# A change to a kernel

A Trainium2 kernel in raw Bass. Each change is traced through the code before it is run; then its result is given, and at the end why.

## The inputs

The reference program's inputs, by name, type and shape:

~~~text
x: float32 [4, 256, 256]
fside_BxSxS_0: float32 [4, 256, 256]
cond_512: float32 [4, 64]
L0_cond_w: float32 [256]
L0_cond_u: float32 [256]
L0_attn_W: float32 [256, 256]
L0_attn_g1: float32 [16]
L0_attn_g2: float32 [16]
L0_attn_g3: float32 [16]
L0_cond2_w: float32 [256]
L0_cond2_u: float32 [256]
L0_ffn_weight: bfloat16 [256, 256]
L0_ffn_bias: bfloat16 [256]
L1_cond_w: float32 [256]
L1_cond_u: float32 [256]
L1_attn_w_q: float32 [256, 256]
L1_attn_w_k: float32 [256, 256]
L1_attn_w_v: float32 [256, 256]
L1_attn_w_o: float32 [256, 256]
L1_cond2_w: float32 [256]
L1_cond2_u: float32 [256]
L1_ffn_w1: float32 [1024, 256]
L1_ffn_w2: float32 [256, 1024]
~~~

## The kernel

This version passes the check below. Parts that the changes do not touch are left out, as marked.

~~~python
from contextlib import ExitStack
import numpy as np
import concourse.bass as bass
from concourse import mybir
ALU = mybir.AluOpType
ACT = mybir.ActivationFunctionType
AX = mybir.AxisListType.X
F32 = mybir.dt.float32
BF16 = mybir.dt.bfloat16
F16 = mybir.dt.float16
UP = 1024.0
FP8 = mybir.dt.float8e4
P = 128
B, T, C = 4, 256, 256
HALF = C // P
TT = T // P
SEG = HALF * T
N = B * SEG
H, D = 16, 16
SLOT = 32
CH = 4
PAIRS = H // 2
LAYERS = 4
# ... lines 24 to 50 left out
def build(nc, xT_d, kT_d, vec_d, cond_d, gains_d, gcol_d, attn0_d, attn0p_d, ffn0_d, bias0_d, attn1_d, w1_d, w2_d,
          ident_d, rope_d, out_d):
    ctx = ExitStack()
    with ctx:
        def sb(name, shape, dt=F32):
            return ctx.enter_context(nc.sbuf_tensor(name, shape, dt))
        S = {n: ctx.enter_context(nc.semaphore(n)) for n in LOADS + STEPS}
        xT = sb("xT", [P, N])
        kT = sb("kT", [P, N])
        sg = sb("sg", [P, N])
        ek = sb("ek", [P, N])
        ekv = sb("ekv", [P, N])
        G = [sb(f"G{l}", [P, N]) for l in range(LAYERS)]
        RING = 3
        DT = [sb(f"DT{i}", [P, SEG + 8]) for i in range(2)]
        mid = sb("mid", [P, 2, 2, SEG])
        fwd = sb("fwd", [P, RING, 2, SEG])
        bwd = sb("bwd", [P, 2, 2, SEG])
# ... lines 69 to 77 left out
        ident = sb("ident", [P, P])
# ... lines 79 to 88 left out
        gv = sb("gv", [P, 1])
        escale = sb("escale", [P, 1])
        w0 = sb("w0", [P, 2, HALF, C])
        w0p = sb("w0p", [P, HALF, C])
# ... lines 93 to 96 left out
        kpf = sb("kp", [P, 2 * 2 * TT * H * SLOT])
        kp = kpf[:].rearrange("p (n r s) -> p n r s", n=2, s=SLOT)
        WIDE = 3 * D
        kv = kpf[:, 0:2 * TT * H * WIDE].rearrange("p (n r s) -> p n r s", n=2, s=WIDE)
        TP = [sb(f"TP{i}", [P, CH, T]) for i in range(4)]
        E = sb("E", [P, 6, 2, 2 * T])
        vt = sb("vt", [P, 3, TT * H, 2 * D])
# ... lines 104 to 106 left out
        yB = sb("yB", [P, HALF, T])
        wq = sb("wq", [P, 2, HID * HALF], BF16)
        ytok = sb("ytok", [P, TT, C])
        yT = sb("yT", [P, HALF, T])
# ... lines 111 to 123 left out
        kT1 = [TP[0], TP[1], TP[2]]
# ... lines 125 to 127 left out
        kTb = [bfv[:, 2], bfv[:, 3]]
        rot1 = [G[1][:, i * SEG:(i + 1) * SEG].rearrange("p (h d) -> p h d", d=D) for i in range(2)]
        rot2 = [G[1][:, (2 + i) * SEG:(3 + i) * SEG].rearrange("p (h d) -> p h d", d=D) for i in range(2)]
        w1a = G[0][:, :].rearrange("p (h n c) -> p h n c", h=HALF, n=4)
        otile = ek[:, 0:2 * C].rearrange("p (i c) -> p i c", i=2)
        xq8 = E[:, 0, 0, :].bitcast(FP8)
        y8 = E[:, 1, :, :].rearrange("p r c -> p (r c)").bitcast(BF16).rearrange("p (b c) -> p b c", b=B)
        w1f = G[3][:, :]
        w2f = wide[:, 0:HALF * HID]
        w1q = wq[:, 0]
# ... lines 138 to 149 stand in the diff
        PM = ctx.enter_context(nc.psum_tensor("PM", [P, 2, 512], F32))
        PO = ctx.enter_context(nc.psum_tensor("PO", [P, 2, 512], F32))
        def seg(b, lo=0, n=SEG):
            return slice(b * SEG + lo, b * SEG + lo + n)
# ... lines 154 to 169 stand in the diff
        def steps0(p, part, lag):
            return [n for n in range(RAMP, BEFORE) if PART_AT[n, part] + lag == p]
        def steps1(p, i, lag=0):
            return [n for n, at in LATE.items() if at[i] + lag == p]
        def prep(p, lag):
# ... lines 175 to 181 stand in the diff
        TURN_AT = (19, 21, 27, 29, 35, 36, 40, 41)
        DOWN_AT = (20, 22, 28, 30, 36, 37, 41, 42)
        PROJ_AT = (13, 21, 29, 35)
        ROWS_AT = (15, 23, 31, 37)
# ... lines 186 to 192 stand in the diff
            return [t for t, at in enumerate(table) if at == p]
        def again_at(p):
            q, odd = divmod(p + 2, 2)
            return [] if odd or not 0 <= q < B * CH else [divmod(q, CH)]
        def turny_at(p):
            return [b for b in range(B) if PAIRS * (b + 1) + 2 == p]
# ... lines 199 to 214 left out
        def _(sp):
            sp.dma_start(cond[:], cond_d.partition_broadcast(P)).then_inc(S["ld_cond"], 16)
            sp.dma_start(kT[:, seg(0)], kT_d[:, seg(0)]).then_inc(S["ld_k0"], 16)
            sp.dma_start(vec[:], vec_d).then_inc(S["ld_vec"], 16)
            for b in range(2):
                sp.dma_start(xT[:, seg(b)], xT_d[:, seg(b)]).then_inc(S[f"ld_x{b}"], 16)
            sp.dma_start(gcol[:], gcol_d).then_inc(S["ld_gcol"], 16)
            sp.dma_start(gains[:], gains_d.partition_broadcast(P)).then_inc(S["ld_gains"], 16)
            sp.dma_start(kT[:, seg(1)], kT_d[:, seg(1)]).then_inc(S["ld_k1"], 16)
            for b in range(2, B):
                sp.dma_start(xT[:, seg(b)], xT_d[:, seg(b)]).then_inc(S[f"ld_x{b}"], 16)
            sp.dma_start(w0[:], attn0_d).then_inc(S["ld_attn0"], 16)
            sp.dma_start(ident[:], ident_d).then_inc(S["ld_ident"], 16)
            for b in range(2, B):
                sp.dma_start(kT[:, seg(b)], kT_d[:, seg(b)]).then_inc(S[f"ld_k{b}"], 16)
# ... lines 230 to 233 left out
            sp.dma_start(w0p[:], attn0p_d).then_inc(S["ld_attn0p"], 16)
# ... lines 235 to 243 left out
        def _(pool):
# ... lines 245 to 285 left out
            for u in range(TT):
                at = D + 1 + u
# ... lines 288 to 311 left out
        def _(act):
# ... lines 313 to 325 left out
            def prepare(n):
                l, b, r = wkv_at(n)
                if n == 2:
                    act.wait_ge(S["num_early"], 1)
                elif n > 2:
                    act.wait_ge(S[f"mid_added{n % 2}"], added(n - 2))
                for h in range(HALF):
                    nc.scalar.activation(mid[:, n % 2, 0, h * T:(h + 1) * T], kT[:, seg(b, h * T, T)], ACT.Exp,
                                         bias=vec[:, 1, l, h:h + 1]).then_inc(S["prep_done"], 1)
                if n == 0:
                    act.wait_ge(S["decay_ready"], 1 + LAYERS)
                if n >= 2:
                    act.wait_ge(S["scan_done"], 4 * (n - 1))
                nc.scalar.activation(DT[n % 2][:, 0:SEG].rearrange("p (h t) -> p h t", t=T)[:, :, 1:T],
                                     dec[:, l, b, :, None].broadcast_to([P, HALF, T - 1]),
                                     ACT.Copy).then_inc(S["prep_done"], 1)
# ... lines 342 to 369 left out
            def square0(b):
# ... lines 371 to 373 left out
                nc.scalar.activation(sq, PM[:, 0, :], ACT.Square).then_inc(S["sq0_done"], 1)
# ... lines 375 to 386 left out
            def weight_round(n):
                act.wait_ge(S["wscale_done"], 1)
                w = (w1f, w2f)[n]
                nc.scalar.activation(w, w, ACT.Copy, scale=wsc[:, 4 + n:5 + n],
                                     bias=ROUND).then_inc(S["wround_done"], 1)
            def kT_copy(b, k):
                act.wait_ge(S["ktr0_done"], HALF * b + k + 1)
                if b >= 2:
                    act.wait_ge(S["qk0_done"], PAIRS * (b - 2) + 4 * k + 4)
                rows = PM[:, k, :].rearrange("p (c t) -> p c t", t=T)
                nc.scalar.activation(khigh[b % 2][:, 2 * k:2 * k + 2], rows, ACT.Copy).then_inc(S["kT0_done"], 1)
                nc.scalar.activation(qhigh[b % 2][:, 2 * k:2 * k + 2], rows, ACT.Copy,
                                     scale=gq[:]).then_inc(S["kT0_done"], 1)
            def yT_copy(b, turned, used, done, scale=1.0):
                act.wait_ge(S[turned], b + 1)
                if b >= 1:
                    act.wait_ge(S[used], b)
                nc.scalar.activation(yT[:], PM[:, 1, :].rearrange("p (h t) -> p h t", h=HALF),
                                     ACT.Copy, scale=scale).then_inc(S[done], 1)
            def rows_copy(q, bank, ready, used, done):
# ... lines 407 to 409 left out
                nc.scalar.activation(yc[:, q % 2], PO[:, bank, 0:T], ACT.Copy).then_inc(S[done], 1)
            def turned_copy(o):
                act.wait_ge(S["pv2_done"], 2 * o + 2)
                if o >= 2:
                    act.wait_ge(S["out0_done"], o // 2)
                nc.scalar.activation(yB[:, o % 2], PO[:, 1, (o % 2) * T:(o % 2 + 1) * T],
                                     ACT.Copy, scale=gv[:]).then_inc(S["bc_done"], 1)
# ... lines 417 to 423 left out
            for p in range(SLOTS0):
                b, j = divmod(p, PAIRS)
                if p < B * PAIRS:
                    act.wait_ge(S["qk0_done"], p + 1)
                    if p >= 6:
                        act.wait_ge(S["pv2_done"], (p - 6) // 2 + 1)
                    nc.scalar.activation(E[:, p % 6], PS[:, 2 * (p % 2):2 * (p % 2) + 2, :], ACT.Exp,
# ... lines 431 to 448 stand in the diff
                for n in steps0(p, 4, 3):
# ... lines 450 to 461 stand in the diff
                nc.scalar.activation(y8[:, b], PS[:, b, :], ACT.Copy, scale=sc8[:, 5:6]).then_inc(S["y8_done"], 1)
                if b >= 1:
                    tanh(2, b - 1)
            tanh(2, B - 1)
            def hqT_copy(t):
# ... lines 467 to 469 left out
                nc.scalar.activation(hqT[t % 2], PO[:, 1, :].bitcast(BF16), ACT.Copy,
                                     bias=-128.0).then_inc(S["po1_free"], 1)
            def square(t):
# ... lines 473 to 475 left out
                nc.scalar.activation(hsq[t % 2], hrelu[t % 2], ACT.Square).then_inc(S["sqr_done"], 1)
            def tanh_rows(b):
                act.wait_ge(S["out1_done"], b + 1)
                nc.scalar.activation(sg[:, seg(b)], PM[:, 1, :], ACT.Tanh, scale=0.5).then_inc(S["tanh_done"], 1)
                nc.scalar.activation(x3tok[b], PM[:, 1, :].rearrange("p (u c) -> p u c", u=TT),
                                     ACT.Copy).then_inc(S["x3_done"], 1)
            def g3_copy(b):
                act.wait_ge(S["g3tr_done"], b + 1)
                nc.scalar.activation(G[3][:, seg(b)], PM[:, 0, :], ACT.Copy).then_inc(S["g3_done"], 1)
            def yT1_copy(b):
# ... lines 486 to 488 left out
                nc.scalar.activation(yT[:], PO[:, 1, :].rearrange("p (h t) -> p h t", h=HALF),
                                     ACT.Copy).then_inc(S["po1_free"], 1)
            def again_copy(b, c):
                act.wait_ge(S["qre_done"], CH * b + c + 1)
                if b >= 2:
                    act.wait_ge(S["s1_done"], 2 * PAIRS * (b - 1))
                nc.scalar.activation(qT1[b % 2][:, c, :], PO[:, 1, 0:T], ACT.Copy).then_inc(S["po1_free"], 1)
            def v1_copy(b):
                act.wait_ge(S["vproj_done"], b + 1)
# ... lines 498 to 504 stand in the diff
                if b >= 2:
                    act.wait_ge(S["mx_mm_done"], PAIRS * (b - 1))
                nc.scalar.activation(qTb[b % 2], PM[:].rearrange("p k (c t) -> p (k c) t", t=T),
                                     ACT.Copy).then_inc(S["qTb_done"], 1)
            def kT1_copy(b):
                act.wait_ge(S["ktr_done"], b + 1)
                if b >= 3:
# ... lines 512 to 520 stand in the diff
                if 0 <= p < B * PAIRS:
                    if p >= 4:
                        act.wait_ge(S["pv1_done"], (p - 4) // 2 + 1)
                    for i in range(2):
                        act.wait_ge(S["s1_done"], 2 * p + i + 1)
                        nc.scalar.activation(E[:, p % 4, i, 0:384], PS[:, i, 0:384], ACT.Exp,
# ... lines 527 to 543 left out
                for bb in tiles(PROJ_AT, p):
                    tanh_rows(bb)
                for t in tiles(HID_AT, p):
                    square(t)
                for n in steps1(p, 0, -1):
                    prepare(n)
                if p == -PAIRS:
                    prepare(BEFORE + 1)
                for n in steps1(p, 3):
                    nc.scalar.preload_act_table_set("natural_log_exp_and_others")
                    if n == BEFORE + 1:
                        wkv(BEFORE)
                    wkv(n)
        @block.vector
        def _(dve):
# ... lines 559 to 563 left out
            def gate(n):
                l, b, r = wkv_at(n)
                dve.wait_ge(S["rec_done"], n + 1)
                if n == 0:
                    dve.wait_ge(S["num_early"], 1)
                nc.vector.scalar_tensor_tensor(G[l][:, seg(b)], fwd[:, r, 0], 1e8, fwd[:, r, 1], ALU.min,
                                               ALU.mult).then_inc(S["gate_ready"], 1)
            def inputs(n):
                l, b, r = wkv_at(n)
                if l == 0:
                    dve.wait_ge(S["ek_raw"], b + 1)
                    dve.wait_ge(S["decay_ready"], 1)
                    link(nc.vector.tensor_scalar(ek[:, seg(b)], ek[:, seg(b)], EXP30, None, ALU.min))
                    nc.vector.scalar_tensor_tensor(ekv[:, seg(b)], kT[:, seg(b)], fb[:, b:b + 1], ek[:, seg(b)],
                                                   ALU.mult, ALU.mult).then_inc(S["ekv_done"], 1)
                dve.wait_ge(S["prep_done"], 3 * n + 2)
                nc.vector.tensor_scalar(mid[:, n % 2, 0], mid[:, n % 2, 0], EXP30, None,
                                        ALU.min).then_inc(S["m_done"], 1)
                dve.wait_ge(S["m_done"], n + 1)
                nc.vector.scalar_tensor_tensor(mid[:, n % 2, 1], kT[:, seg(b)], fb[:, b:b + 1], mid[:, n % 2, 0],
                                               ALU.mult, ALU.mult).then_inc(S["mv_done"], 1)
            def ahead(n, i):
                l, b, r = wkv_at(n)
                dve.wait_ge(S["prep_done"], 3 * n + 3)
                dve.wait_ge(S["ekv_done"], b + 1)
                if n >= RING:
                    dve.wait_ge(S["gate_ready"], n + 1 - RING)
                src = (ek, ekv)[i]
                nc.vector.tensor_tensor_scan(fwd[:, r, i], DT[n % 2][:, 0:SEG], src[:, seg(b)], 0.0, ALU.mult,
                                             ALU.add).then_inc(S["scan_done"], 1)
            def behind(n, i):
                l, b, r = wkv_at(n)
                if n >= 3:
                    dve.wait_ge(S[f"back_added{n % 2}"], added(n - 2))
                src = (ek, ekv)[i]
                nc.vector.tensor_tensor_scan(bwd[:, n % 2, i, 0:SEG - 1][:, ::-1], src[:, seg(b, 1, SEG - 1)][:, ::-1],
                                             DT[n % 2][:, 1:SEG][:, ::-1], 0.0, ALU.add,
                                             ALU.mult).then_inc(S["scan_done"], 1)
            def summed(n, i, done):
# ... lines 603 to 606 left out
                nc.vector.tensor_tensor(fwd[:, n, i], fwd[:, n, i], mid[:, n, i], ALU.add).then_inc(S[done], 1)
            def gated(s, b):
                dve.wait_ge(S["tanh_done"], B * s + b + 1)
                dve.wait_ge(S["gate_ready"], B * s + b + 1)
                nc.vector.scalar_tensor_tensor(sg[:, seg(b)], sg[:, seg(b)], 1.0, G[s][:, seg(b)], ALU.add,
                                               ALU.mult).then_inc(S["a_done"], 1)
# ... lines 613 to 616 left out
            def normed(b):
                dve.wait_ge(S["rs0_done"], 2 * b + 2)
                if b >= 2:
                    dve.wait_ge(S["ktr0_done"], HALF * (b - 1))
                    dve.wait_ge(S["pv0_done"], CH * (b - 1))
# ... lines 622 to 627 left out
            def low_parts(b, k):
                dve.wait_ge(S["kT0_done"], 2 * (HALF * b + k) + 2)
                rows, cs = PM[:, k, :].rearrange("p (c t) -> p c t", t=T), slice(2 * k, 2 * k + 2)
# ... lines 631 to 634 left out
            def residual(done, n, s, b):
                dve.wait_ge(S[done], n)
                nc.vector.tensor_tensor(xT[:, seg(b)], PM[:, 1, :], xT[:, seg(b)], ALU.add).then_inc(S["x_done"], 1)
# ... lines 638 to 658 left out
            nc.vector.tensor_scalar(gv[:], gcol[:, 3:4], 1 / UP, None, ALU.mult).then_inc(S["gains_done"], 1)
            inputs(1)
            sums0(0)
            ahead(1, 0)
            normed(0)
            ahead(1, 1)
            behind(1, 0)
            behind(1, 1)
            low_parts(0, 0)
            low_parts(0, 1)
            def links(q):
                b, c = divmod(q, CH)
                rows = PO[:, 0, T:2 * T].rearrange("p (u g e) -> p u g e", u=TT, g=4)
# ... lines 672 to 677 stand in the diff
                    dve.wait_ge(S["pv2_done"], q - 1)
                src = kv[:, b % 2].rearrange("p (v h) e -> p v h e", v=TT)[:, :, 4 * c:4 * c + 4, 0:D]
# ... lines 680 to 690 stand in the diff
                                             ALU.max))
                link(nc.vector.reciprocal(wsc[:, 4:6], wsc[:, 2:4]))
                link(nc.vector.tensor_reduce(sc8[:, 2:3], PO[:, 1, P:2 * P], AX, ALU.max))
                link(nc.vector.tensor_scalar(sc8[:, 2:3], sc8[:, 2:3], EPS_Q8, None, ALU.max))
                link(nc.vector.reciprocal(sc8[:, 6:7], sc8[:, 2:3]))
                nc.vector.tensor_scalar(w8q[:], w8[:], sc8[:, 6:7], None, ALU.mult,
                                        saturate=False).then_inc(S["wscale_done"], 1)
            def weight_ternary(n):
                w, q = ((w1f, w1q), (w2f, w2q))[n]
                dve.wait_ge(S["wround_done"], n + 1)
                link(nc.vector.tensor_scalar(q, w, -ROUND, 1.0, ALU.add, ALU.min))
                nc.vector.tensor_scalar(q, q, -1.0, None, ALU.max).then_inc(S["wq_done"], 1)
# ... lines 703 to 705 left out
            for p in range(SLOTS0):
                b, j = divmod(p, PAIRS)
                for bb in prep(p, 4):
                    normed(bb)
                for i, (n, part) in enumerate(parts(p)):
                    if part == 0:
                        inputs(n)
                    elif part <= 2:
                        ahead(n, part - 1)
                    else:
# ... lines 716 to 736 stand in the diff
                if p == 0:
                    dve.wait_ge(S["ld_ffn0"], 32)
                    nc.vector.tensor_reduce(sc8[:, 0:1], w8[:].rearrange("p h c -> p (h c)"), AX, ALU.max,
                                            apply_absolute_value=True).then_inc(S["w8max_done"], 1)
# ... lines 741 to 763 stand in the diff
            nc.vector.tensor_tensor(sc8[:, 5:6], sc8[:, 2:3], sc8[:, 3:4], ALU.mult)
            link(nc.vector.reciprocal(sc8[:, 7:8], sc8[:, 3:4]))
# ... lines 766 to 772 stand in the diff
                    link(nc.vector.tensor_scalar(y8[:, b, h * T:(h + 1) * T], y8[:, b, h * T:(h + 1) * T],
                                                 bias8[:, h:h + 1], None, ALU.add))
# ... lines 775 to 781 stand in the diff
                dve.wait_ge(S["qkproj_done"], TT * b + u + 1)
                if b >= 1:
                    dve.wait_ge(S["qkp_done"], 2 * (TT * (b - 1) + u + 1))
                rows = 2 * H
                first = nc.vector.tensor_tensor(rot1[u], ps, rope[:, u, 0, None, :].broadcast_to([P, rows, D]), ALU.mult)
                sines = rope[:, u, 1, :].rearrange("p (a e) -> p a e", a=2)
                nc.vector.tensor_tensor(rot2[u].rearrange("p h (a e) -> p h a e", a=2), swapped,
                                        sines[:, None].broadcast_to([P, rows, 2, D // 2]),
                                        ALU.mult).then_inc(S["rope_done"], 1)
                link(first)
                if b == 0:
                    dve.wait_ge(S["rope_done"], u + 1)
                    dst = kp[:, 0].rearrange("p (n u h) s -> p n u h s", n=2, u=TT)[:, :, u, :, 0:D]
                    nc.vector.tensor_tensor(dst, rot1[u].rearrange("p (n h) d -> p n h d", n=2),
                                            rot2[u].rearrange("p (n h) d -> p n h d", n=2),
                                            ALU.add).then_inc(S["qkp_done"], 2)
            def negmax(n):
                b, j = divmod(n, PAIRS)
                dve.wait_ge(S["mx_mm_done"], n + 1)
                if j == 0:
                    dve.wait_ge(S["qtr_done"], b + 1)
                for u, (lo, hi) in enumerate(((0, P), (P, 3 * P))):
                    at0 = max_bank(n)
                    nc.vector.tensor_reduce(kp[:, b % 2, u * H + 2 * j:u * H + 2 * j + 2, D], PS[:, at0:at0 + 2, lo:hi], AX,
                                            ALU.max, negate=True).then_inc(S["negmax_done"], 1)
            def heads_out(q):
                b, c = divmod(q, CH)
                rows = PO[:, 0, T:2 * T].rearrange("p (u g e) -> p u g e", u=TT, g=4)
# ... lines 810 to 813 left out
                nc.vector.tensor_tensor(ytok[:, :, c * 64:(c + 1) * 64].rearrange("p u (g d) -> p u g d", g=4),
                                        rows[:, :, :, 0:D],
                                        rrec[:, q % 4].rearrange("p g u -> p u g")[:, :, :, None]
                                        .broadcast_to([P, TT, 4, D]), ALU.mult).then_inc(S["y1_done"], 1)
            def gated_rows(b):
                dve.wait_ge(S["tanh_done"], 3 * B + b + 1)
                dve.wait_ge(S["g3_done"], b + 1)
                nc.vector.scalar_tensor_tensor(sg[:, seg(b)], sg[:, seg(b)], 1.0, G[3][:, seg(b)], ALU.add,
                                               ALU.mult).then_inc(S["a_done"], 1)
# ... lines 823 to 839 left out
            def xqT_copy(b):
                dve.wait_ge(S["xqtr_done"], b + 1)
                nc.vector.tensor_copy(xqT[b].rearrange("p u k t -> p (u k t)"),
                                      PO[:, 1, 0:SEG // 2].bitcast(BF16)).then_inc(S["po1_free"], 1)
# ... lines 844 to 867 left out
            def final(t):
# ... lines 869 to 873 left out
                nc.vector.scalar_tensor_tensor(otile[:, t % 2], PO[:, 1 if t < 4 else 0, 0:C], fs[:, b, 11, u:u + 1], x3tok[b][:, u],
                                               ALU.mult, ALU.add).then_inc(S["res_done"], 1)
            for p in SLOTS1:
# ... lines 877 to 893 left out
                for bb in tiles(ROWS_AT, p):
                    quantise(bb)
# ... lines 896 to 901 stand in the diff
                    if n == BEFORE + 1:
                        gate(BEFORE)
                    gate(n)
                for n in steps1(p, 0):
                    inputs(n)
                for n in steps1(p, 1):
                    ahead(n, 0)
                for n in steps1(p, 1, 1):
                    ahead(n, 1)
# ... lines 911 to 915 left out
        def _(pe):
# ... lines 917 to 927 left out
            def turn0(b, k):
# ... lines 929 to 932 left out
                for c in (2 * k, 2 * k + 1):
                    for u in range(TT):
                        at = (c % 2) * T + u * P
# ... lines 936 to 940 left out
            def turn(b, first, done, wait):
                for s, n in wait:
                    pe.wait_ge(S[s], n)
                for c in range(CH):
                    for u in range(TT):
                        src = kp[:, b % 2, first + u * H + 4 * c:first + u * H + 4 * c + 4, :]
                        at = (c % 2) * T + u * P
                        ins = nc.tensor.transpose(PM[:, c // 2, at:at + P], src.rearrange("p g s -> p (g s)"), ident[:])
                ins.then_inc(S[done], 1)
# ... lines 950 to 964 left out
            def values0(q):
                b, c = divmod(q, CH)
                pe.wait_ge(S["e0_done"], 2 * q + 2)
                if q == 0:
                    pe.wait_ge(S["pads_set"], 2)
                else:
                    pe.wait_ge(S["y0_done"], q)
                for v in range(TT):
                    for g in range(4):
                        ins = nc.tensor.matmul(PO[SLOT * g:SLOT * (g + 1), 0, 0:T], kv[:, b % 2, v * H + 4 * c + g, D:WIDE],
                                               E[:, (2 * q + g // 2) % 6, g % 2, v * T:(v + 1) * T],
                                               start=(v == 0), stop=(v == TT - 1))
                ins.then_inc(S["pv0_done"], 1)
            def columns0(q):
                at = q // 2 % 2 * T
# ... lines 980 to 982 left out
                elif q % 2 == 0:
                    pe.wait_ge(S["bc_done"], q // 2)
                for v in range(TT):
                    for g in range(4):
                        ins = nc.tensor.matmul(PO[SLOT * g:SLOT * (g + 1), 1, at:at + T], vr[:, q % 2, v * 4 + g, :],
                                               E[:, (2 * q + g // 2) % 6, g % 2, v * T:(v + 1) * T],
                                               start=(q % 2 == 0 and v == 0), stop=(q % 2 == 1 and v == TT - 1),
                                               skip_group_check=True)
                ins.then_inc(S["pv2_done"], 1)
            def turn_rows(q, bank, ready, done):
# ... lines 993 to 996 left out
                ins.then_inc(S[done], 1)
            def turn_y(b, done, wait):
                for s, n in wait:
                    pe.wait_ge(S[s], n)
                for h in range(HALF):
                    for u in range(TT):
                        ins = nc.tensor.transpose(PM[:, 1, h * T + u * P:h * T + (u + 1) * P],
                                                  ytok[:, u, h * P:(h + 1) * P], ident[:])
                ins.then_inc(S[done], 1)
            def project_out(w, ready, n, done):
                pe.wait_ge(S[ready], n)
                for o in range(HALF):
                    for k in range(HALF):
# ... lines 1010 to 1028 stand in the diff
                turn0(0, k)
            for p in range(SLOTS0):
                b, j = divmod(p, PAIRS)
                if p < B * PAIRS:
# ... lines 1033 to 1053 stand in the diff
                    pe.wait_ge(S["w8max_done"], 1)
                    nc.tensor.matmul(PO[:, 1, P:2 * P], sc8[:, 0:1].broadcast_to([P, P]), ident[:],
                                     start=True, stop=True).then_inc(S["wsum_done"], 1)
            pe.wait_ge(S["xmax_done"], 1)
            nc.tensor.matmul(PM[:, 0, 0:P], sc8[:, 1:2].broadcast_to([P, P]), ident[:],
# ... lines 1059 to 1067 left out
            def project_qk(b):
# ... lines 1069 to 1071 left out
                else:
                    pe.wait_ge(S["kT1_done"], b)
                for u in range(TT):
                    if b >= 3:
                        pe.wait_ge(S["g3_done" if u == 0 else "x3_done"], b - 2)
                    for k in range(HALF):
                        ins = nc.tensor.matmul(PM[:, u, :], sg[:, seg(b, k * T + u * P, P)],
                                               w1a[:, k, 0:2, :].rearrange("p n c -> p (n c)"),
# ... lines 1080 to 1091 stand in the diff
                c = j // 2
                if j == 0:
                    pe.wait_ge(S["kTb_done"], b + 1)
# ... lines 1095 to 1104 stand in the diff
                at0 = max_bank(n)
                q, k = qTb[b % 2], kTb[b % 2]
                for u in range(TT):
                    for i in range(2):
                        r = SLOT * (2 * (j % 2) + i)
                        ins = nc.tensor.matmul(PS[:, at0 + i, u * P:(2 * u + 1) * P],
                                               q[r:r + ROWS, c, u * P:(u + 1) * P],
                                               k[r:r + ROWS, c, 0:(u + 1) * P], start=True, stop=True)
                ins.then_inc(S["mx_mm_done"], 1)
            def scores1(p):
                b, j = divmod(p, PAIRS)
                c = j // 2
                if j % 2 == 0:
                    pe.wait_ge(S["po1_free"], PO1["again", b, c] + 1)
# ... lines 1119 to 1125 stand in the diff
                        if v == 0 and p >= 1:
                            pe.wait_ge(S["e1_done"], 2 * (p - 1) + i + 1)
                        r = SLOT * (2 * (j % 2) + i)
                        ins = nc.tensor.matmul(PS[:, i, 2 * v * P:2 * P + v * P], k[r:r + ROWS, c, v * P:(v + 1) * P],
# ... lines 1130 to 1132 left out
            def values1(q):
                b, c = divmod(q, CH)
                pe.wait_ge(S["e1_done"], 4 * q + 4)
                if c == 0:
                    pe.wait_ge(S["v1_done"], b + 1)
                    pe.wait_ge(S["v_ones"], 1)
# ... lines 1139 to 1150 left out
            def turn_again(b, c):
                pe.wait_ge(S["negmax_done"], 2 * (PAIRS * b + 2 * c + 2))
                free1(("again", b, c), downs(PAIRS * b + 2 * c - 2))
                for u in range(TT):
                    src = kp[:, b % 2, u * H + 4 * c:u * H + 4 * c + 4, :]
                    ins = nc.tensor.transpose(PO[:, 1, u * P:(u + 1) * P], src.rearrange("p g s -> p (g s)"), ident[:])
                ins.then_inc(S["qre_done"], 1)
            def turn_y1(b):
                pe.wait_ge(S["y1_done"], CH * (b + 1))
# ... lines 1160 to 1165 left out
            def turn_gates(b):
                pe.wait_ge(S["gate_ready"], 3 * B + b + 1)
                pe.wait_ge(S["kT1_done"], min(b + 3, B))
                if b >= 1:
                    pe.wait_ge(S["g3_done"], b)
                for u in range(TT):
                    for k in range(HALF):
                        at = u * C + k * P
                        ins = nc.tensor.transpose(PM[:, 0, at:at + P], G[3][:, seg(b, k * T + u * P, P)], ident[:])
                ins.then_inc(S["g3tr_done"], 1)
            def project_rows(b):
                pe.wait_ge(S["kT1_done"], min(b + 3, B))
                if b >= 1:
                    pe.wait_ge(S["x3_done"], b)
                for u in range(TT):
                    for k in range(HALF):
                        at = u * C + k * P
                        nc.tensor.matmul(PM[:, 1, at:at + P], xT[:, seg(b, k * T + u * P, P)], ident[:],
                                         start=(u == 0 and k == 0), stop=False, skip_group_check=True)
                pe.wait_ge(S["po1_free"], PO1["rows", b] + 1)
# ... lines 1186 to 1190 left out
            def turn_x(b):
                pe.wait_ge(S["xqb_done"], b + 1)
                free1(("x", b), downs(ROWS_AT[b]))
                for u in range(TT):
                    for k in range(HALF):
                        at = (u * HALF + k) * P
# ... lines 1197 to 1199 left out
            def hidden(t):
# ... lines 1201 to 1203 left out
                pe.wait_ge(S["negmax_done"], 2 * min(HID_AT[t] + LEAD + 1, B * PAIRS))
                if hid_bank(t) == 0:
                    pe.wait_ge(S["e1_done"], 2 * B * PAIRS)
# ... lines 1207 to 1221 left out
            def down(t):
# ... lines 1223 to 1226 left out
                else:
                    pe.wait_ge(S["y1_done"], B * CH)
                if t >= 1:
                    pe.wait_ge(S["res_done"], t)
                for k in range(HID // P):
                    ins = nc.tensor.matmul(PO[:, bank, 0:C], hqT[t % 2][:, k * P:(k + 1) * P], w2q[:, k * C:(k + 1) * C],
                                           start=(k == 0), stop=(k == HID // P - 1))
                ins.then_inc(S["ffn1_done"], 1)
            for p in SLOTS1:
                b, j = p // PAIRS, p % PAIRS
                if 0 <= p < B * PAIRS:
# ... lines 1238 to 1247 stand in the diff
                    turn_rows((p - 3) // 2, 0, "rows1_done", "turned1_done")
                if j == 0 and b + 1 < B:
# ... lines 1250 to 1259 stand in the diff
                for bb in tiles(PROJ_AT, p):
                    project_rows(bb)
# ... lines 1262 to 1317 left out
~~~

## The check

Each version is built for the chip and then run in the instruction-level simulator with its race detector on. The run must end, and the outputs must be finite and agree with the reference within bounds. A version can fail by a data race, a semaphore race, a deadlock, NaN or inf, wrong values, a read of memory that it has not written, or a refusal by the build. The simulator fills memory that was never written with NaN and refuses most reads of bytes that still belong to an earlier tile. The race detector takes semaphore waits and drains, with what follows from them, as order. Queue order serves between TensorE's matmuls and transposes, except in the row-tile case below; on another engine it does not order a compute instruction's write after an earlier compute instruction's read, whatever the distance. It also counts as data races, when nothing orders them, two engines on one PSUM bank and 32-partition quadrant, reads included; two matmuls from different row tiles of one tiling mode into one bank and quadrant; and two Pool instructions in which different Q7 cores both read or both write the same 16 partitions, the cores being counted from each operand's start partition. A wait on an engine's compute instruction covers its earlier compute instructions. Most reads of SBUF or PSUM bytes last written under another tensor's name are refused, padding included.

## Change 1, to the kernel above

~~~diff
--- before.py
+++ after.py
@@ -138,12 +138,12 @@
         w2q = wq[:, 1]
         wjunk = E[:, 4].rearrange("p i c -> p (i c)").bitcast(BF16)
         x3tok = [G[2][:, i * SEG:(i + 1) * SEG].rearrange("p (u c) -> p u c", u=TT) for i in range(B)]
-        xrnd = [fwd[:, 0, i, :].rearrange("p (u c) -> p u c", u=TT) for i in range(2)]
+        xrnd = [ekv[:, i * SEG:(i + 1) * SEG].rearrange("p (u c) -> p u c", u=TT) for i in range(2)]
         xqb = [mid[:, 0, i, 0:SEG // 2].bitcast(BF16).rearrange("p (u c) -> p u c", u=TT) for i in range(2)]
         xqT = [bwd[:, 0, i // 2, (i % 2) * SEG // 2:(i % 2 + 1) * SEG // 2].bitcast(BF16)
                .rearrange("p (u k t) -> p u k t", u=TT, k=HALF) for i in range(B)]
         hrelu = [fwd[:, 1 + i].rearrange("p n c -> p (n c)") for i in range(2)]
-        hsq = [t[:, 1].rearrange("p n c -> p (n c)") for t in (bwd, mid)]
+        hsq = [ek[:, SEG:3 * SEG], mid[:, 1].rearrange("p n c -> p (n c)")]
         hqb = [kT[:, i * HID // 2:(i + 1) * HID // 2].bitcast(BF16) for i in range(2)]
         hqT = [kT[:, HID + i * HID // 2:HID + (i + 1) * HID // 2].bitcast(BF16) for i in range(2)]
         PS = ctx.enter_context(nc.psum_tensor("PS", [P, 4, 512], F32))
@@ -154,16 +154,16 @@
         def wkv_at(n):
             return n // B, n % B, n % RING
         RAMP = 2
-        BEFORE = 3 * LAYERS
-        FILL = (2, 2, 2, 2, 1, 2, 1, 1)
+        BEFORE = 3 * B - 1
+        FILL = (2, 2, 1, 2, 1, 2, 2, 1)
         PART_AT = {}
         for at in range(B * PAIRS):
             for _ in range(FILL[at % PAIRS]):
                 n, part = divmod(len(PART_AT), 5)
                 if n + RAMP < BEFORE:
                     PART_AT[n + RAMP, part] = at
-        LATE = {BEFORE + 1: (-8, -8, -7, 0, 3), BEFORE + 2: (1, 2, 4, 8, 10),
-                BEFORE + 3: (6, 7, 9, 12, 14)}
+        LATE = {BEFORE + 1: (0, 0, 2, 6, 8), BEFORE + 2: (3, 4, 6, 9, 11),
+                BEFORE + 3: (7, 8, 10, 13, 14), BEFORE + 4: (11, 12, 14, 17, 18)}
         PREP = {1: 1, 2: PAIRS, 3: 2 * PAIRS}
         def parts(p):
             return [key for key, at in PART_AT.items() if at == p]
@@ -175,7 +175,7 @@
             return [b for b, at in PREP.items() if at + lag == p]
         def added(n):
             return 16 * len([m for m in range(1, n + 1) if m % 2 == n % 2])
-        SLOTS0 = B * PAIRS + 6
+        SLOTS0 = B * PAIRS + 7
         TILES = B * TT
         LEAD = 4
         HID_AT = (17, 19, 25, 27, 33, 34, 38, 39)
@@ -186,7 +186,7 @@
         G3_AT = (12, 20, 28, 30)
         SLOTS1 = range(-PAIRS, DOWN_AT[-1] + 1)
         def max_bank(n):
-            return 2 if n >= LEAD or n % 2 == 0 else 0
+            return 0 if n == 1 else 2
         def hid_bank(t):
             return 0 if t >= TILES - 4 and t % 2 else 2
         def tiles(table, p):
@@ -431,18 +431,19 @@
                                          bias=negc[:], scale=escale[:]).then_inc(S["e0_done"], 1)
                 if p == 0:
                     weight_abs(1)
+                if p == 1:
                     wkv(1)
+                if j == 2 and 1 <= b <= B:
+                    yT_copy(b - 1, "ytr0_done", "out0_done", "yT0_done", gv[:])
                 if p % 2 == 0 and 0 <= p // 2 - 1 < B * CH:
                     rows_copy(p // 2 - 1, 0, "pv0_done", "turned0_done", "rows0_done")
                 for bb in prep(p, 1):
                     square0(bb)
                 for bb in prep(p, 3):
                     rms(bb)
-                if j == 3 and 1 <= b <= B:
-                    yT_copy(b - 1, "ytr0_done", "out0_done", "yT0_done", gv[:])
                 for bb in prep(p, 5):
                     kT_copy(bb, 0)
-                for bb in prep(p, 6):
+                for bb in prep(p, 7):
                     kT_copy(bb, 1)
                 if p % 4 == 3 and p >= 7 and (p - 7) // 4 < B * HALF:
                     turned_copy((p - 7) // 4)
@@ -450,12 +451,13 @@
                     wkv(n)
                 for n in steps0(p, 0, -2):
                     prepare(n)
-                if p in (20, 29):
-                    weight_round((p - 20) // 9)
-                if p == 34:
+                if p in (3, 5):
+                    weight_round((p - 3) // 2)
+                if p == 28:
+                    prepare(BEFORE)
+                if p == 32:
                     for bb in range(B - 1):
                         tanh(1, bb)
-                    prepare(BEFORE)
             tanh(1, B - 1)
             for b in range(B):
                 act.wait_ge(S["ffn0_done"], b + 1)
@@ -498,7 +500,7 @@
                 act.wait_ge(S["wq_done"], 2)
                 if b >= 3:
                     act.wait_ge(S["pv1_done"], CH * (b - 2))
-                nc.scalar.activation(vt[:, b % 3, :, 0:D], PM[:, 0, :].rearrange("p (h d) -> p h d", d=D),
+                nc.scalar.activation(vt[:, b % 3, :, 0:D], (PS[:, 3, :], PM[:, 0, :])[b > 0].rearrange("p (h d) -> p h d", d=D),
                                      ACT.Copy).then_inc(S["v1_done"], 1)
             def qTb_copy(b):
                 act.wait_ge(S["qtr_done"], b + 1)
@@ -512,9 +514,13 @@
                     act.wait_ge(S["s1_done"], 2 * PAIRS * (b - 2))
                 if b >= 2:
                     act.wait_ge(S["mx_mm_done"], PAIRS * (b - 1))
-                nc.scalar.activation(kTb[b % 2], PM[:].rearrange("p k (c t) -> p (k c) t", t=T),
-                                     ACT.Copy).then_inc(S["kTb_done"], 1)
-                nc.scalar.activation(kT1[b % 3][:], PM[:].rearrange("p k (c t) -> p (k c) t", t=T),
+                rows = (PS[:, 0:2], PM[:])[b > 0]
+                if b >= 1:
+                    nc.scalar.activation(kTb[b % 2], rows.rearrange("p k (c t) -> p (k c) t", t=T),
+                                         ACT.Copy).then_inc(S["kTb_done"], 1)
+                else:
+                    act.wait_ge(S["kTb_done"], 1)
+                nc.scalar.activation(kT1[b % 3][:], rows.rearrange("p k (c t) -> p (k c) t", t=T),
                                      ACT.Copy).then_inc(S["kT1_done"], 1)
             for p in SLOTS1:
                 b, j = p // PAIRS, p % PAIRS
@@ -672,6 +678,11 @@
                 rec = rrec[:, q % 4].rearrange("p g u -> p u g")
                 dve.wait_ge(S["turned0_done"], q + 1)
                 link(nc.vector.reciprocal(rec, rows[:, :, :, D]))
+                if b >= 1 and c == 0:
+                    dve.wait_ge(S["ytr0_done"], b)
+                nc.vector.tensor_tensor(ytok[:, :, c * 64:(c + 1) * 64].rearrange("p u (g d) -> p u g d", g=4),
+                                        rows[:, :, :, 0:D], rec[:, :, :, None].broadcast_to([P, TT, 4, D]),
+                                        ALU.mult).then_inc(S["y0_done"], 1)
                 if q == 0:
                     dve.wait_ge(S["pads_set"], 5)
                 if q >= 2:
@@ -680,11 +691,6 @@
                 dst = vr[:, q % 2].rearrange("p (v g) e -> p v g e", v=TT)[:, :, :, (q % 2) * D:(q % 2 + 1) * D]
                 nc.vector.tensor_tensor(dst, src, rec[:, :, :, None].broadcast_to([P, TT, 4, D]),
                                         ALU.mult).then_inc(S["vcols_done"], 1)
-                if b >= 1 and c == 0:
-                    dve.wait_ge(S["ytr0_done"], b)
-                nc.vector.tensor_tensor(ytok[:, :, c * 64:(c + 1) * 64].rearrange("p u (g d) -> p u g d", g=4),
-                                        rows[:, :, :, 0:D], rec[:, :, :, None].broadcast_to([P, TT, 4, D]),
-                                        ALU.mult).then_inc(S["y0_done"], 1)
             def weight_scale():
                 dve.wait_ge(S["wsum_done"], 1)
                 link(nc.vector.tensor_scalar(wsc[:, 2:4], PO[:, 1, 0:2], 1.0 / (HID * C), EPS_BIT, ALU.mult,
@@ -716,21 +722,24 @@
                         behind(n, part - 3)
                     if i == 0 and p % 2 == 1 and 0 <= (p - 3) // 2 < B * CH:
                         links((p - 3) // 2)
-                    if i == 0 and j == 5 and 1 <= b <= B:
+                    if i == 0 and j == 6 and 1 <= b <= B:
                         residual("out0_done", b, 0, b - 1)
-                if not parts(p) and j == 5:
+                    if i == 0 and p == 2:
+                        gate(1)
+                        gated(0, 1)
+                        weight_scale()
+                if not parts(p) and j == 6:
                     residual("out0_done", b, 0, b - 1)
                 if not parts(p) and p % 2 == 1 and 0 <= (p - 3) // 2 < B * CH:
                     links((p - 3) // 2)
-                if p == 1:
-                    gate(1)
                 for n in steps0(p, 4, 4):
                     gate(n)
                 for bb in prep(p, 0):
-                    gated(0, bb)
+                    if bb > 1:
+                        gated(0, bb)
                 for bb in prep(p, 6):
                     low_parts(bb, 0)
-                for bb in prep(p, 7):
+                for bb in prep(p, 8):
                     low_parts(bb, 1)
                 for bb in prep(p, 2):
                     sums0(bb)
@@ -741,23 +750,25 @@
                 if p == 1:
                     dve.wait_ge(S["ld_ident"], 16)
                     nc.vector.tensor_copy(identb[:], ident[:])
-                if p == 4:
-                    weight_scale()
-                if p in (33, 35):
-                    weight_ternary((p - 33) // 2)
-                if p == 34:
+                if p in (28, 29):
+                    weight_ternary(p - 28)
+                if p == 30:
+                    inputs(BEFORE)
+                if p in (30, 31):
+                    ahead(BEFORE, p - 30)
+                if p == 32:
+                    behind(BEFORE, 0)
+                if p == 33:
                     dve.wait_ge(S["ktr0_done"], HALF * B)
                     dve.wait_ge(S["vcols_done"], B * CH)
                     nc.vector.memset(kp[:, :, :, D:SLOT], 0.0).then_inc(S["kp_clear"], 1)
-                    inputs(BEFORE)
+                if p == 34:
                     for bb in range(B - 1):
                         gated(1, bb)
                         largest(bb)
-            ahead(BEFORE, 0)
             gated(1, B - 1)
             largest(B - 1)
             nc.vector.tensor_reduce(sc8[:, 1:2], pm[:], AX, ALU.max).then_inc(S["xmax_done"], 1)
-            ahead(BEFORE, 1)
             dve.wait_ge(S["xbc_done"], 1)
             link(nc.vector.tensor_reduce(sc8[:, 3:4], PM[:, 0, 0:P], AX, ALU.max))
             link(nc.vector.tensor_scalar(sc8[:, 3:4], sc8[:, 3:4], EPS_Q8, None, ALU.max))
@@ -766,7 +777,7 @@
             for b in range(B):
                 nc.vector.tensor_scalar(xq8[:, seg(b)], sg[:, seg(b)], sc8[:, 7:8], None,
                                         ALU.mult, saturate=False).then_inc(S["xq8_done"], 1)
-            behind(BEFORE, 0)
+            behind(BEFORE, 1)
             for b in range(B):
                 dve.wait_ge(S["y8_done"], b + 1)
                 for h in range(HALF):
@@ -775,7 +786,6 @@
                 nc.vector.tensor_tensor(xT[:, seg(b)], xT[:, seg(b)], y8[:, b], ALU.add).then_inc(S["x_done"], 1)
                 if b == 1:
                     gated(2, 0)
-            behind(BEFORE, 1)
             def rotary(b, u):
                 ps = PM[:, u, :].rearrange("p (h d) -> p h d", d=D)
                 swapped = PM[:, u, :].rearrange("p (h a e) -> p h a e", a=2, e=D // 2)[:, :, ::-1, :]
@@ -896,6 +906,10 @@
                     xqT_copy(bb)
                 for t in tiles(DOWN_AT, p):
                     final(t)
+                if p == -PAIRS + 3:
+                    dve.wait_ge(S["ktr_done"], 1)
+                    nc.vector.tensor_copy(kTb[0], PS[:, 0:2].rearrange("p k (c t) -> p (k c) t",
+                                                                       t=T)).then_inc(S["kTb_done"], 1)
                 if p in (-2, 5, 13):
                     gated(2, {-2: 1, 5: 2, 13: 3}[p])
                 for n in steps1(p, 4):
@@ -1010,19 +1024,21 @@
                         ins = nc.tensor.matmul(PM[:, 1, o * T:(o + 1) * T], w[:, k, o * P:(o + 1) * P], yT[:, k, :],
                                                start=(k == 0), stop=(k == HALF - 1))
                 ins.then_inc(S[done], 1)
-            def project_both(b):
-                pe.wait_ge(S["yT0_done"], b + 1)
-                if b == 0:
-                    pe.wait_ge(S["ld_attn0p"], 16)
-                for n, (w, k, src) in enumerate(((w0[:, 1], 0, yT), (w0[:, 1], 1, yT), (w0p, 0, yB), (w0p, 1, yB))):
-                    if n == 2:
-                        pe.wait_ge(S["bc_done"], 2 * b + 1)
-                    if n == 3:
-                        pe.wait_ge(S["bc_done"], 2 * b + 2)
+            def project_both(b, part):
+                if part == 0:
+                    pe.wait_ge(S["yT0_done"], b + 1)
+                    if b == 0:
+                        pe.wait_ge(S["ld_attn0p"], 16)
+                else:
+                    pe.wait_ge(S["bc_done"], 2 * b + 2)
+                w, src = ((w0[:, 1], yT), (w0p, yB))[part]
+                for k in range(HALF):
                     for o in range(HALF):
                         ins = nc.tensor.matmul(PM[:, 1, o * T:(o + 1) * T], w[:, k, o * P:(o + 1) * P], src[:, k, :],
-                                               start=(n == 0 and o == 0), stop=(n == 3), skip_group_check=True)
-                ins.then_inc(S["out0_done"], 1)
+                                               start=(part == 0 and k == 0 and o == 0), stop=(part == 1 and k == 1),
+                                               skip_group_check=True)
+                if part == 1:
+                    ins.then_inc(S["out0_done"], 1)
             project0(0)
             pe.wait_ge(S["ld_ident"], 16)
             for k in range(HALF):
@@ -1033,21 +1049,23 @@
                     scores0(p)
                 if j == 2 and 1 <= b <= B:
                     turn_y(b - 1, "ytr0_done", [("y0_done", CH * b), ("qT0_done", 4 * min(b + 1, B))])
+                if p % 2 == 0 and 0 <= (p - 2) // 2 < B * CH:
+                    values0((p - 2) // 2)
                 if p % 2 == 0 and 0 <= (p - 4) // 2 < B * CH:
                     columns0((p - 4) // 2)
-                if p % 2 == 0 and 0 <= (p - 2) // 2 < B * CH:
-                    values0((p - 2) // 2)
                 if p % 2 == 1 and 0 <= (p - 3) // 2 < B * CH:
                     turn_rows((p - 3) // 2, 0, "rows0_done", "turned0_done")
                 for bb in prep(p, 1):
                     project0(bb)
-                if j == 4 and 1 <= b <= B:
-                    project_both(b - 1)
+                if j == 3 and 1 <= b <= B:
+                    project_both(b - 1, 0)
                 for bb in prep(p, 5):
                     turn0(bb, 0)
-                for bb in prep(p, 6):
+                if j == 5 and 1 <= b <= B:
+                    project_both(b - 1, 1)
+                for bb in prep(p, 7):
                     turn0(bb, 1)
-                if p == 3:
+                if p == 1:
                     pe.wait_ge(S["wabs_done"], 2)
                     pe.wait_ge(S["pads_set"], 3)
                     nc.tensor.matmul(PO[:, 1, 0:2], ones[:], wsc[:, 0:2], start=True, stop=True)
@@ -1080,12 +1098,33 @@
                                                start=(k == 0), stop=(k == HALF - 1))
                     ins.then_inc(S["qkproj_done"], 1)
             def project_v(b):
-                pe.wait_ge(S["rope_done"], TT * b + 1)
+                if b == 0:
+                    pe.wait_ge(S["y8_done"], B)
+                else:
+                    pe.wait_ge(S["rope_done"], TT * b + 1)
+                at = (PS[:, 3], PM[:, 0])[b > 0]
                 for u in range(TT):
                     for k in range(HALF):
-                        ins = nc.tensor.matmul(PM[:, 0, u * C:(u + 1) * C], sg[:, seg(b, k * T + u * P, P)],
+                        ins = nc.tensor.matmul(at[:, u * C:(u + 1) * C], sg[:, seg(b, k * T + u * P, P)],
                                                w1a[:, k, 2, :], start=(k == 0), stop=(k == HALF - 1))
                 ins.then_inc(S["vproj_done"], 1)
+            def turn_both():
+                pe.wait_ge(S["v_ones"], 1)
+                for u in range(TT):
+                    pe.wait_ge(S["qkp_done"], 2 * u + 2)
+                    for at0, first, done in ((PS[:, 0:2], TT * H, "ktr_done"), (PM[:], 0, "qtr_done")):
+                        if u == 0:
+                            if first == 0:
+                                pe.wait_ge(S["rope_done"], TT)
+                            else:
+                                pe.wait_ge(S["y8_done"], 2)
+                        for c in range(CH):
+                            src = kp[:, 0, first + u * H + 4 * c:first + u * H + 4 * c + 4, :]
+                            at = (c % 2) * T + u * P
+                            ins = nc.tensor.transpose(at0[:, c // 2, at:at + P], src.rearrange("p g s -> p (g s)"),
+                                                      ident[:])
+                        if u == 1:
+                            ins.then_inc(S[done], 1)
             ROWS = SLOT
             def maxima(n):
                 b, j = divmod(n, PAIRS)
@@ -1095,10 +1134,13 @@
                     pe.wait_ge(S["qTb_done"], b + 1)
                 if n == 0:
                     pe.wait_ge(S["y8_done"], B)
-                elif n >= LEAD:
+                    pe.wait_ge(S["v1_done"], 1)
+                elif n == 1:
+                    pe.wait_ge(S["kT1_done"], 1)
+                elif n == 2:
+                    pe.wait_ge(S["negmax_done"], 2)
+                else:
                     pe.wait_ge(S["negmax_done"], 2 * n)
-                elif n >= 2:
-                    pe.wait_ge(S["negmax_done"], 2 * (n - 1))
                 rounded = [t for t, at in enumerate(HID_AT) if at < n - LEAD]
                 if rounded:
                     pe.wait_ge(S["relu_done"], len(rounded))
@@ -1119,7 +1161,7 @@
                 if j == 0:
                     pe.wait_ge(S["kT1_done"], b + 1)
                 if p == 0:
-                    pe.wait_ge(S["negmax_done"], 2 * LEAD)
+                    pe.wait_ge(S["negmax_done"], 4)
                 q, k = qT1[b % 2], kT1[b % 3]
                 for v in range(TT):
                     for i in range(2):
@@ -1238,10 +1280,10 @@
                     scores1(p)
                 for bb in turny_at(p):
                     turn_y1(bb)
+                if 0 <= p + LEAD < B * PAIRS:
+                    maxima(p + LEAD)
                 for bb, c in again_at(p):
                     turn_again(bb, c)
-                if 0 <= p + LEAD < B * PAIRS:
-                    maxima(p + LEAD)
                 if p % 2 == 0 and 0 <= (p - 2) // 2 < B * CH:
                     values1((p - 2) // 2)
                 if p % 2 == 1 and 0 <= (p - 3) // 2 < B * CH:
@@ -1250,10 +1292,12 @@
                     project_qk(b + 1)
                 if j == 1 and b + 1 < B:
                     project_v(b + 1)
-                if j == 2 and b + 1 < B:
+                if p == -PAIRS + 2:
+                    turn_both()
+                if j == 2 and 0 < b + 1 < B:
                     turn(b + 1, 0, "qtr_done", [("qkp_done", 2 * TT * (b + 2)), ("v1_done", b + 2),
                                                 ("rope_done", TT * (b + 2)), ("v_ones", 1)])
-                if j == 3 and b + 1 < B:
+                if j == 3 and 0 < b + 1 < B:
                     turn(b + 1, TT * H, "ktr_done", [("qTb_done", b + 2)])
                 for bb in tiles(G3_AT, p):
                     turn_gates(bb)
~~~

### Trace

1. Hunks, in order.
- Views: `xrnd` moves from `fwd[:, 0]` to `ekv` segments 0 and 1. `hsq[0]` moves from `bwd[:, 1]` to `ek` segments 1 and 2.
- Tables: `BEFORE` goes from 12 to 11. `FILL` is reordered, and `LATE` now holds n = 12, 13, 14, 15. `SLOTS0` is 39. `max_bank` gives 0 only for n = 1.
- ScalarE phase 0: `wkv(1)`, `yT_copy`, `kT_copy`, `weight_round`, `prepare(BEFORE)` and `tanh` move.
- ScalarE phase 1: `v1_copy` and `kT1_copy` read PS for b = 0, and the first `kTb` copy goes to VectorE.
- VectorE: `links` puts y0 before the value columns. `gate(1)`, `gated(0, 1)`, `weight_scale`, the ternary steps and the scans of n = 11 move.
- TensorE: `project_both` is split in two. `values0` now precedes `columns0`. `project_v(0)` uses PS bank 3, `turn_both` is new, and the waits in `maxima` and the order against `turn_again` change.

2. Moved views. `LATE[15] = (11, 12, 14, 17, 18)`, and 15 % 3 = 0, so n = 15 holds `fwd[:, 0]` until its gate at slot 18. `xrnd` is used from `ROWS_AT[0] = 15`, which explains its move. `ekv` segments 0 and 1 are last scanned by n = 12 and n = 13, by slot 7. `ek` segments 1 and 2 are scanned by n = 13 and n = 14 before `HID_AT[0] = 17`. n = 15 scans segment 3, and `otile` is in segment 0. There is no overlap. The body of `quantise` is left out.

3. Do the phase 0 tables cover n = 2 to 10 once each? `FILL` sums to 13 and 9 × 5 = 45 parts are needed. Slots 0 to 23 take 39, and slots 24 to 27 take 2, 2, 1, 1. The last part of n = 10 is at slot 27. n = 3 part 0 has index 5, at slot 3, so `prepare(3)` is at slot 1. `prepare(11)` at slot 28 waits for `scan_done` 40, which n = 0 to 9 supply. The VectorE steps of n = 11 follow at 30, 31, 32 and after the loop, which is one of each.

4. Weight chain. `weight_abs(1)` is at ScalarE slot 0, the `wsum` matmul at TensorE slot 1, and `weight_scale` at VectorE slot 2. `w8max_done` comes from VectorE slot 0. The sums in PO bank 1 are written at slot 1, and `columns0(0)` comes at slot 4. `weight_round` at 3 and 5 waits for `wscale_done`. No cycle appears.

5. Split `project_both`. Part 0 is at j = 3 and part 1 at j = 5, both in PM bank 1, with one `start` at the first matmul. Does another matmul enter bank 1 between them? `turn0(bb, 0)` at j = 5 writes bank 0, and `turn0(bb, 1)` runs at PREP + 7, so j = 7 for b = 2 and 3, or slot 8 for b = 1. `turn_y` is at j = 2, before part 0. The group stays intact, and `residual` at j = 6 waits for `out0_done`.

6. `turn_both`. The k rows go to PS banks 0 and 1 after `y8_done` 2, which frees those banks. The q rows go to PM after `rope_done` 2, so both VectorE reads are over. VectorE copies `kTb[0]` after `ktr_done`, and ScalarE waits for `kTb_done` 1 before reading the same PS banks. That keeps the two readers apart. `maxima(1)` writes bank 0 after `kT1_done` 1. `project_v(0)` writes PS bank 3 after `y8_done` 4, and `maxima(0)` waits for `v1_done` 1. These close.

7. Late steps on ScalarE, run by hand. The unchanged lines in the `SLOTS1` loop are
`for n in steps1(p, 0, -1): prepare(n)` and
`if p == -PAIRS: prepare(BEFORE + 1)`.
Formerly BEFORE + 1 = 13 had `at[0] = -8`. The first line then wanted slot -9, which is outside `range(-8, 43)`, so the special line supplied the only call. Now BEFORE + 1 = 12 has `at[0] = 0`. At p = -8 the special line calls `prepare(12)`. At p = -1 the first line finds 0 - 1 = -1 and calls `prepare(12)` again. No hunk touches either line.

8. Does the second call block? Its waits are `mid_added0` for `added(10)` and `scan_done >= 44`, both already passed by the first call. It runs, writes `mid[:, 0, 0]` and `DT[0]` again, and adds 3 to `prep_done`.

9. Counts. `prepare` of n = 0 to 11 gives 36. The first `prepare(12)` brings 39 and the second 42. VectorE `inputs(12)` at slot 0 waits for 3 × 12 + 2 = 38, which the first call meets. Its in-place `ALU.min` on `mid[:, 0, 0]` therefore has no order of its own against the second Exp. Other chains through TensorE may happen to order this one, and some of those lines are left out.

10. n = 13 at `LATE[13] = (3, 4, 6, 9, 11)`. ScalarE calls `prepare(13)` at the end of slot 2, bringing 43, 44 and 45. VectorE `inputs(13)` at slot 3 waits for 41, already true from the second `prepare(12)`. It reads and rewrites `mid[:, 1, 0]`, which the Exp of `prepare(13)` writes. Could another wait order them? `negmax(7)` would follow `scores1(3)`, which waits for `e1_done` of slot 2. Those exponentials precede `prepare(13)` in the ScalarE queue, and a wait covers only earlier instructions. `again_copy` of slot 2 comes ahead of it too, as far as the printed lines show. Nothing printed orders the pair.

11. The shift persists. `ahead(13, ·)` waits for 42 in place of 45, so the read of `DT[1]` is also not ordered after its copy. n = 14 (waits 44 and 45, real 46 to 48) and n = 15 (waits 47 and 48, real 49 to 51) run one prepare short as well. All increments come from one engine in its queue order, so the semaphore itself is sound. The faulty pairs are VectorE against ScalarE accesses of `mid` and `DT`.

12. Weighing. The bank moves, split projection and buffer moves close on printed lines. The duplicated `prepare(12)` is certain from the tables and lets every later `prep_done` wait pass a whole prepare early. No wait becomes unreachable, so a deadlock is unlikely. Wrong gate values could follow, but the detector should meet the unordered access to `mid` first. The forecast is a data race in the late wkv steps.

Verdict before the run: it fails with a data race (chance of passing: 4 in 100).

### Result

The version failed with a data race.

~~~text
RaceCondition: Single-core race (core 0)
READ(mid) without proper synchronization with prior op WRITE(mid) which is Activation instruction #181, but this READ is only synchronized with Activation instructions through #180.
Prior Instruction I-658 : ACT Activation wait:S[mid_added0]>=80 out=[dt.float32@mid_set:[[2048, 128], [1, 256]]] in=[dt.float32@kT_set:[[2048, 128], [1, 256]], dt.float32@vec_set+14:[[16, 128], [1, 1]], 1, 0] func=ActivationFunctionType.Exp  update:S[prep_done]++1
Current Instruction I-1603 : DVE TensorScalarPtr wait:S[prep_done]>=38 out=[dt.float32@mid_set:[[2048, 128], [1, 512]]] in=[dt.float32@mid_set:[[2048, 128], [1, 512]], 10686474223616] op0=AluOpType.min reverse0=False op1=AluOpType.bypass reverse1=False apply_transpose=False is_tensor_scalar_addr=False is_scalar_tensor_tensor=False is_tensor_tensor_scan=False negate_second_output=False  update:S[m_done]++1
~~~

## Trying a fix

Step 7 found it. The current instruction is `inputs(12)`, waiting for `prep_done` 38, which the first `prepare(12)` meets; Activation #181, writing `mid`, is the first Exp of the second. The repair must leave one call; here the one at the slot before `LATE[12][0]` stays, so the special call goes.

~~~diff
--- before.py
+++ after.py
@@ -554,6 +554,4 @@
                 for n in steps1(p, 0, -1):
                     prepare(n)
-                if p == -PAIRS:
-                    prepare(BEFORE + 1)
                 for n in steps1(p, 3):
                     nc.scalar.preload_act_table_set("natural_log_exp_and_others")
~~~

With one `prepare(12)`, at slot -1, `prep_done` stands at 39 after it, and n = 13, 14 and 15 again end at 42, 45 and 48, so the waits in `inputs` and `ahead` count the right writes. The remaining call needs `mid_added0` 80 and `scan_done` 44, both supplied in the first phase, so no cycle appears. The first race may have hidden another in the moved buffers or banks, partly on left-out lines; a pass is still the likelier end. Chance of passing: 77 in 100.

The patched version passed the check.

The pass confirms that one `prepare(12)`, at slot -1, leaves no race that the check finds and no deadlock; the patched version was not run on a chip. The patch cures the fault and gives up only the early call at slot -8. That `mid_added0` reaches 80 in the first phase rests on left-out Pool lines. No hunk was tested alone.

## Why change 1 failed

A wait for at least a count orders only what that count covers. The check takes semaphore waits, with what follows from them, as order, and the count comes from the code.

Before the change, 13 stood first in `LATE` with slot -8. `steps1(p, 0, -1)` would have needed slot -9, outside `SLOTS1`, so the special line made the only call and each later count matched its own prepare.

A chip is exposed too. The engines synchronize only through semaphores, so an Exp can overwrite `mid` around the clamp, and later waits can pass one prepare early (not run).

The trace in hindsight. The trace's forecast was right, and by the real cause: step 7 found the double call and step 9 the pair that the run reported.

Step 5 has one false detail: "`turn0(bb, 0)` at j = 5". For bb = 1 it runs at slot 6, so j = 6; only bb = 2 and 3 fall at j = 5. That changes nothing, as slot 6 precedes every `project_both`.

The message settles step 9's doubt about "other chains": none ordered the second Exp. The counts of steps 10 and 11, on n = 13 to 15, follow by arithmetic, but their pairs were not reached in the failing run. Step 11's claim that the read of `DT[1]` is not ordered does not follow from the counts alone: `scores1(4)` waits for the exponentials of slot 3, which follow `prepare(13)` in the ScalarE queue, and `maxima(8)` follows `scores1(4)`. If `negmax(8)` stands before `ahead(13, 0)` in the VectorE queue, which the left-out lines decide, that chain orders the read after the copy. The patched version lacks that shift. Step 2's "by slot 7" for the last `ekv` scan rests on the left-out slot lines of `behind`, and step 10 on partly left-out chains.

To carry over. When a schedule table shifts which step comes first, check every special-case call that stood in for an out-of-range slot. Count the calls per step, since one duplicate lets every later wait for a fixed count on that semaphore pass early.
